# A change to a kernel

A Trainium2 kernel in raw Bass. Each change is traced through the code before it is run; then its result is given, and at the end why.

## The inputs

From the reference program:

~~~python
kernel_name = 'mk_metaformer_d2_conv_nchw256_r2_2eb6fe'
~~~

The reference program's inputs, by name, type and shape:

~~~text
x: float32 [8, 128, 48, 48]
L0_conv_W_f: float32 [32, 128]
L0_conv_b_f: float32 [32]
L0_conv_gamma_f: float32 [32]
L0_conv_beta_f: float32 [32]
L0_conv_mean_f: float32 [32]
L0_conv_var_f: float32 [32]
L0_conv_W_g: float32 [32, 128]
L0_conv_b_g: float32 [32]
L0_conv_gamma_g: float32 [32]
L0_conv_beta_g: float32 [32]
L0_conv_mean_g: float32 [32]
L0_conv_var_g: float32 [32]
L0_conv_W_h: float32 [128, 128]
L0_conv_b_h: float32 [128]
L0_conv_gamma_h: float32 [128]
L0_conv_beta_h: float32 [128]
L0_conv_mean_h: float32 [128]
L0_conv_var_h: float32 [128]
L0_ffn_router_w: float32 [8, 128]
L0_ffn_w1: float32 [8, 128, 128]
L0_ffn_b1: float32 [8, 128]
L0_ffn_w2: float32 [8, 128, 128]
L0_ffn_b2: float32 [8, 128]
L1_conv_w_off: float32 [27, 128, 3, 3]
L1_conv_b_off: float32 [27]
L1_conv_weight: float32 [128, 128, 3, 3]
L1_conv_bias: float32 [128]
L1_conv_gamma: float32 [128]
L1_conv_beta: float32 [128]
L1_ffn_W_gat: float32 [128, 16]
L1_ffn_att_src: float32 [4, 4]
L1_ffn_att_dst: float32 [4, 4]
L1_ffn_b_gat: float32 [16]
L1_ffn_ln_gamma: float32 [16]
L1_ffn_ln_beta: float32 [16]
L1_ffn_W1: float32 [4, 128, 256]
L1_ffn_b1: float32 [4, 256]
L1_ffn_W2: float32 [4, 256, 128]
L1_ffn_b2: float32 [4, 128]
L1_ffn_edge_index: int32 [2, 524288]
~~~

## The kernel

This version passes the check below. Parts that the changes do not touch are left out, as marked.

~~~python
import concourse.bass as bass
from concourse import mybir
from contextlib import ExitStack
F32 = mybir.dt.float32
I32 = mybir.dt.int32
BF16 = mybir.dt.bfloat16
ALU = mybir.AluOpType
ACT = mybir.ActivationFunctionType
AX = mybir.AxisListType
IMAGES, D, SIDE = 8, 128, 48
PIX = SIDE * SIDE
T = IMAGES * PIX
TILE = 128
TILES = T // TILE
CHUNK = 384
TPC = CHUNK // TILE
# ... lines 17 to 20 left out
TAPS = 9
BIG = 1.0e30
class Steps:
    def __init__(self, eng, sem, base=0):
        self.eng, self.sem, self.base, self.n = eng, sem, base, 0
# ... lines 26 to 34 left out
class Core:
    def __init__(self, nc, ctx):
# ... lines 37 to 40 left out
        self.ident = ctx.enter_context(nc.sbuf_tensor("ident", [128, 128], F32))
        self.mean_w = ctx.enter_context(nc.sbuf_tensor("mean_w", [128, 128], F32))
        self.ones = ctx.enter_context(nc.sbuf_tensor("ones", [128, 128], F32))
        self.eps = ctx.enter_context(nc.sbuf_tensor("eps", [128, 2], F32))
        self.open = {}
    def semaphore(self, ctx, name):
        if id(ctx) not in self.open:
            mine = self.open[id(ctx)] = []
            def close():
                self.nc.clear_and_free_semaphores(mine)
                self.nc.all_engine_barrier()
                del self.open[id(ctx)]
            ctx.callback(close)
        handle = self.nc.alloc_semaphore(name=name)
        self.open[id(ctx)].append(handle)
        return handle
def setup(core):
    nc = core.nc
    with ExitStack() as ctx:
        zeroed = core.semaphore(ctx, "zeroed")
        made = core.semaphore(ctx, "made")
        block = ctx.enter_context(nc.Block())
        @block.gpsimd
        def _(pool):
            pool.memset(core.ident[:, :], 0.0).then_inc(zeroed, 1)
            pool.wait_ge(zeroed, 1)
            pool.affine_select(out=core.ident[:, :], in_=core.ident[:, :], compare_op=ALU.not_equal,
                               fill=1.0, base=0, pattern=[[-1, 128]], channel_multiplier=1).then_inc(made, 1)
            pool.wait_ge(made, 1)
        @block.vector
        def _(dve):
            dve.memset(core.mean_w[:, :], 1.0 / D)
            dve.memset(core.ones[:, :], 1.0)
            dve.memset(core.eps[:, 0:1], 1e-6)
            dve.memset(core.eps[:, 1:2], 1e-5)
def normalise(core, name, eps_col, weights, row, rows_to, rows_dma=None):
    nc, X, XN, ps = core.nc, core.X, core.XN, core.psum
    LOT = 4
    LOTS = CHUNKS // LOT
    BANK_V = 7
    spread = lambda b: ps[:, LOT + b % 3, 0:CHUNK]
    with ExitStack() as ctx:
        sem = lambda n: core.semaphore(ctx, f"{name}_{n}")
        sb = lambda n, s: ctx.enter_context(nc.sbuf_tensor(f"{name}_{n}", s, F32))
        sq, diag = sb("sq", [128, LOT, CHUNK]), sb("diag", [128, LOT, TPC, TILE])
        std, rstd = sb("std", [128, LOT, TPC]), sb("rstd", [128, LOT, TPC])
        w = sb("w", [128, row]) if weights is not None else core.ident
        if row:
            xs = sb("xs", [128, LOT, CHUNK])
        if rows_dma:
            rows = sb("rows", [128, LOT, TPC, row])
        w_in, mean_done, xc_done, sq_done, var_done, std_done, rstd_done, diag_done = map(sem, (
            "w_in", "mean", "xc", "sq", "var", "std", "rstd", "diag"))
        spread_done, xn_done, xs_done, rows_done, bank_free = map(sem, (
            "spread", "xn", "xs_done", "rows_done", "bank_free"))
        stored = [sem(f"stored{b}") for b in range(LOT)] if rows_dma else []
        rows_out, rows_free = sem("rows_out"), sem("rows_free")
        n_dma = 4 if rows_dma else 0
        block = ctx.enter_context(nc.Block())
        chunk = lambda n: slice(n * CHUNK, (n + 1) * CHUNK) if isinstance(n, int) else bass.ds(n * CHUNK, CHUNK)
        def lots(eng, ahead, body):
            ahead(0, True)
            with eng.Fori(0, LOTS - 1) as i:
                body(i, False)
            body(LOTS - 1, True)
        @block.sync
        def _(sp):
            if weights is not None:
                sp.dma_start(w[:, :], weights).then_inc(w_in, 16)
                sp.wait_ge(w_in, 16)
            if rows_dma:
                with sp.Fori(0, LOTS) as i:
                    for b in range(LOT):
                        n = i * LOT + b
                        sp.wait_ge(rows_out, n + 1)
                        for dst in rows_dma(n):
                            sp.dma_start(dst, rows[:, b, :, :]).then_inc(stored[b], 16)
                    for b in range(LOT):
                        sp.wait_ge(stored[b], 16 * n_dma * (i + 1))
                        sp.sem_inc(rows_free, 1)
        @block.tensor
        def _(pe):
            if weights is not None:
                pe.wait_ge(w_in, 16)
# ... lines 125 to 133 left out
            def body(i, last):
# ... lines 135 to 144 left out
                for b in range(LOT):
                    n = i * LOT + b
                    pe.wait_ge(diag_done, n + 1)
                    pe.wait_ge(xn_done, n + (LOT, 1, 1, 2)[b])
                    nc.tensor.matmul(spread(b), core.ones[:, :],
                                     diag[:, b, :, :].rearrange("p t k -> p (t k)"),
# ... lines 151 to 164 left out
        def _(dve):
# ... lines 166 to 173 left out
            def body(i, last):
# ... lines 175 to 179 left out
                for b in range(LOT):
                    n = i * LOT + b
                    dve.wait_ge(rstd_done, i + 2)
                    nc.vector.tensor_tensor(
                        diag[:, b, :, :],
                        core.ident[:, :].rearrange("p (a k) -> p a k", a=1).to_broadcast([128, TPC, TILE]),
                        rstd[:, b, :].rearrange("p (t a) -> p t a", a=1).to_broadcast([128, TPC, TILE]),
                        ALU.mult).then_inc(diag_done, 1)
# ... lines 188 to 195 left out
        def _(pool):
            pool.sem_inc(spread_done, LOT)
            def squares(i, first=False):
                for b in range(LOT):
                    n = i * LOT + b
                    pool.wait_ge(xc_done, n + 1)
                    if not first:
                        pool.wait_ge(var_done, n - LOT + 1)
                    pool.tensor_tensor(sq[:, b, :], XN[:, chunk(n)], XN[:, chunk(n)],
                                       ALU.mult).then_inc(sq_done, 1)
            def body(i, last):
                if not last:
                    squares(i + 1)
            lots(pool, squares, body)
        @block.scalar
        def _(act):
# ... lines 212 to 215 left out
            def body(i, last):
# ... lines 217 to 220 left out
                if row:
# ... lines 222 to 225 left out
                    for b in range(LOT):
# ... lines 227 to 234 left out
                        else:
                            tiles = slice(n * TPC, (n + 1) * TPC) if last else bass.ds(n * TPC, TPC)
                            nc.scalar.activation(rows_to[:, tiles, :], src, ACT.Copy).then_inc(bank_free, 1)
            lots(act, lambda i, first: None, body)
def attention(core, p):
# ... lines 240 to 248 left out
    GROUPS = CPI // 2
    GT = TPI // GROUPS
    split_after = {TPC * c + 1: CPI + c + 1 for c in range(CPI - 1)}
    with ExitStack() as ctx:
        sem = lambda n: core.semaphore(ctx, f"at_{n}")
        sb = lambda n, s, d=F32: ctx.enter_context(nc.sbuf_tensor(f"at_{n}", s, d))
# ... lines 255 to 273 left out
        w_in, par, xi_ready, fg_mm, fg_out, h_mm, h_out = map(sem, (
            "w_in", "par", "xi_ready", "fg_mm", "fg_out", "h_mm", "h_out"))
        s_mm, s_max, nmaxT, mrow_done, mrow_in, made = map(sem, (
            "s_mm", "s_max", "nmaxT", "mrow", "mrow_in", "made"))
        st_mm, exp_done, pv_done, add_done, o_done, o_free, steps, m_steps = map(sem, (
            "st_mm", "exp", "pv", "add", "o_done", "o_free", "steps", "m_steps"))
        rest_done, part2_done, stacked, split_done, m_zero = map(sem, (
            "rest", "part2", "stacked", "split", "m_zero"))
        var_ready, sd_ready, scaled, x_done = map(sem, ("var_ready", "sd_ready", "scaled", "x_done"))
        turns = sem("turns")
        M_STEPS = 2 * PARTS + 1
        block = ctx.enter_context(nc.Block())
        @block.sync
        def _(sp):
            for r in range(BLOCKS):
                sp.dma_start(w_f[:, r, :], p["w_f"]).then_inc(w_in, 16)
                sp.dma_start(w_g[:, r, :], p["w_g"]).then_inc(w_in, 16)
                for k, which in enumerate("fg"):
                    for j, q in enumerate(("b", "gamma", "beta", "mean", "var")):
                        sp.dma_start(fg_par[r * DK:(r + 1) * DK, k, j:j + 1],
                                     p[f"{q}_{which}"].rearrange("(c a) -> c a", a=1)).then_inc(w_in, 16)
            sp.dma_start(w_h[:, :], p["w_h"]).then_inc(w_in, 16)
            for j, q in enumerate(("b", "gamma", "beta", "mean", "var")):
                sp.dma_start(h_par[:, j, :], p[f"{q}_h"].rearrange("(a c) -> a c", a=1)
                             .to_broadcast([128, D])).then_inc(w_in, 16)
            sp.wait_ge(w_in, 16 * (12 * BLOCKS + 6))
            with sp.Fori(0, IMAGES) as i:
                for g in range(GROUPS):
# ... lines 302 to 308 left out
                    sp.sem_inc(turns, 1)
        @block.tensor
        def _(pe):
            pe.wait_ge(w_in, 16 * (12 * BLOCKS + 6))
            pe.wait_ge(par, 1)
            with pe.Fori(0, IMAGES) as i:
# ... lines 315 to 321 left out
                def turn_maxima(g):
# ... lines 323 to 325 left out
                    pe.sem_inc(turns, 1)
                    nc.tensor.transpose(ps[0:PARTS * GT, 6, 0:TILE], m_wide[:, g, :],
                                        core.ident[:, :]).then_inc(nmaxT, 1)
# ... lines 329 to 364 left out
                with pe.Fori(0, CPI // 2) as cc:
# ... lines 366 to 368 left out
                    pe.sem_inc(turns, 1)
                    def denominators(half):
                        pe.wait_ge(add_done, (r0 + half + 1) * TPI + RING)
                        nc.tensor.matmul(ps[:, 4 + 2 * half, 0:CHUNK], core.ones[:, :], psum_rows[:, half, :],
                                         start=True, stop=True).then_inc(o_done, 1)
                    for j in range(2 * TPI + LAG):
                        if j < 2 * TPI:
                            half, tile = divmod(j, TPI)
                            pe.wait_ge(exp_done, r0 * TPI + j + 1)
                            for n, stack in enumerate((stack1, stack2)):
                                mm = nc.tensor.matmul(ps[:, j % 3, 0:CHUNK],
                                                      stack[:, 0, tile * TILE:(tile + 1) * TILE],
                                                      stack[:, 1, bass.ds((2 * cc + half) * CHUNK, CHUNK)],
# ... lines 382 to 395 left out
        def _(act):
# ... lines 397 to 401 left out
            with act.Fori(0, IMAGES) as i:
                act.wait_ge(o_free, CPI * i + 2)
                act.activation(xi[:, :, :].rearrange("p r c -> p (r c)"), XN[:, bass.ds(i * PIX, PIX)],
# ... lines 405 to 437 left out
                with act.Fori(0, CPI) as c:
# ... lines 439 to 446 left out
        def _(pool):
# ... lines 448 to 458 left out
            with pool.Fori(0, IMAGES * CPI // 2) as i:
                for half in range(2):
                    r = 2 * i + half
                    here = bass.ds(r * CHUNK, CHUNK)
# ... lines 463 to 467 left out
        def _(dve):
# ... lines 469 to 471 left out
            dve.wait_ge(w_in, 16 * (12 * BLOCKS + 6))
# ... lines 473 to 503 left out
            with dve.Fori(0, IMAGES) as i:
# ... lines 505 to 534 left out
                dve.sem_inc(turns, 1)
                with dve.Fori(0, CPI // 2) as cc:
# ... lines 537 to 566 left out
def route_by_logits(core, logits, gates):
    nc, n = core.nc, 8
    with ExitStack() as ctx:
        sb = lambda k, s: ctx.enter_context(nc.sbuf_tensor(f"r0_{k}", s, F32))
# ... lines 571 to 573 left out
        steps, shifted, exped = (core.semaphore(ctx, f"r0_{k}") for k in ("steps", "shifted", "exped"))
        block = ctx.enter_context(nc.Block())
        wide = lambda a: a.rearrange("p (t e) -> p t e", e=1).to_broadcast([128, TILES, n])
        @block.scalar
        def _(act):
            act.wait_ge(shifted, 1)
            act.activation(logits[:, :, :], logits[:, :, :], ACT.Exp).then_inc(exped, 1)
# ... lines 581 to 600 left out
def experts(core, name, n_exp, gates, w1_d, b1_d, w2_d, b2_d, residual, out=None, saved=None):
# ... lines 602 to 605 left out
    with ExitStack() as ctx:
        sem = lambda k: core.semaphore(ctx, f"{name}_{k}")
        sb = lambda k, s: ctx.enter_context(nc.sbuf_tensor(f"{name}_{k}", s, F32))
# ... lines 609 to 618 left out
        w_in, made, gt_done, gT_mm, gT_out, b_mm, h_mm, h_act, hg_done, x_half, x_done, w2_mm = map(sem, (
            "w_in", "made", "gt", "gT_mm", "gT_out", "b_mm", "h_mm", "h_act", "hg", "x_half", "x_done",
            "w2_mm"))
        gated, turns, split, stored, xn_ready = map(sem, ("gated", "turns", "split", "stored", "xn_ready"))
        image_in = [sem(f"image{b}") for b in range(IMAGES)] if saved is not None else []
        block = ctx.enter_context(nc.Block())
# ... lines 625 to 630 left out
        def _(sp):
            sp.wait_ge(made, MADE)
            sp.dma_start(w1[:, :, :].rearrange("p (e a) f -> p e (a f)", e=n_exp), w1_d).then_inc(w_in, 16)
            sp.dma_start(w2[:, :, :], w2_d).then_inc(w_in, 16)
            sp.dma_start(b1[:, :], b1_d).then_inc(w_in, 16)
            for k in range(PARTS):
                sp.dma_start(b2[k * n_exp:(k + 1) * n_exp, :], b2_d).then_inc(w_in, 16)
# ... lines 638 to 641 left out
            sp.wait_ge(w_in, 96)
# ... lines 643 to 646 left out
            if out is not None:
                with sp.Fori(0, IMAGES) as b:
                    sp.wait_ge(x_done, (b + 1) * CPI + 2)
                    sp.sem_inc(turns, 1)
                    sp.dma_start(out.rearrange("b c n -> c b n")[:, bass.ds(b, 1), :],
                                 X[:, bass.ds(b * PIX, PIX)].rearrange("c (b n) -> c b n", b=1)
# ... lines 653 to 655 left out
        def _(pool):
# ... lines 657 to 668 left out
            def fill(b, n):
                pool.wait_ge(gated, n + 1)
                pool.sem_inc(turns, 1)
                tiles = bass.ds(n * TPC, TPC) if not isinstance(n, int) else slice(n * TPC, (n + 1) * TPC)
# ... lines 673 to 675 left out
            with pool.Fori(0, CHUNKS // LOT) as i:
# ... lines 677 to 679 left out
        def _(pe):
            pe.wait_ge(w_in, 96)
            pe.wait_ge(made, MADE)
            def transpose_gates(b, n):
                pe.wait_ge(gt_done, n + 1)
                pe.wait_ge(gT_out, n + 1)
                for t in range(TPC):
                    tr = nc.tensor.transpose(ps[:, BANK_T, t * TILE:(t + 1) * TILE], gt[:, b, t, :],
                                             core.ident[:, :])
                tr.then_inc(gT_mm, 1)
            transpose_gates(0, 0)
            with pe.Fori(0, CHUNKS // LOT) as i:
                for j in range(LOT * U + 1):
                    if j < LOT * U:
# ... lines 694 to 712 left out
                        nc.tensor.matmul(ps[:, BANK_H + u % 2, 0:CHUNK], w1[:, u, :],
                                         XN[:, bass.ds(n * CHUNK, CHUNK)],
# ... lines 715 to 721 left out
        def _(act):
            act.wait_ge(w_in, 96)
# ... lines 724 to 730 left out
            with act.Fori(0, CHUNKS // LOT) as i:
# ... lines 732 to 743 left out
        def _(dve):
# ... lines 745 to 757 left out
            with dve.Fori(0, CHUNKS // LOT) as i:
                for b in range(LOT):
# ... lines 760 to 768 left out
                    here = bass.ds(n * CHUNK, CHUNK)
# ... lines 770 to 784 left out
PAD = 64
CORNERS = (0, 1, SIDE, SIDE + 1)
def offsets(core, p, om, x_dram, table):
    nc, X, XN, ps = core.nc, core.X, core.XN, core.psum
    K3 = 3 * TAPS
    WIDE = SIDE + 2
    ROWS = CHUNK // SIDE
    with ExitStack() as ctx:
        sem = lambda k: core.semaphore(ctx, f"of_{k}")
        sb = lambda k, s: ctx.enter_context(nc.sbuf_tensor(f"of_{k}", s, F32))
# ... lines 795 to 799 left out
        w_in, zeroed, pad_done, conv_mm, conv_out, t_mm, t_out, saved, turns = map(sem, (
            "w_in", "zeroed", "pad", "conv_mm", "conv_out", "t_mm", "t_out", "saved", "turns"))
        block = ctx.enter_context(nc.Block())
        @block.sync
        def _(sp):
            sp.wait_ge(zeroed, 1)
            for y in range(3):
                sp.dma_start(w[:, y, 0:3, 0:K3], p["w_off"][:, 3 * y:3 * y + 3, :]).then_inc(w_in, 16)
            sp.dma_start(bias[SPAN:SPAN + K3, :], p["b_off"].rearrange("(c a) -> c a", a=1)).then_inc(w_in, 16)
# ... lines 809 to 813 left out
            for c, lo, hi in ends:
                sp.dma_start(table[lo:hi, c * D:(c + 1) * D], zeros[0:hi - lo, :]).then_inc(saved, 16)
            sp.wait_ge(w_in, 64)
            sp.wait_ge(saved, 16 * (IMAGES + len(ends)))
        @block.gpsimd
        def _(pool):
# ... lines 820 to 828 left out
            with pool.Fori(0, IMAGES // 2) as i:
                for b in range(2):
                    img = 2 * i + b
                    pool.wait_ge(conv_mm, (img + 1) * CPI)
                    pool.sem_inc(turns, 1)
                    pool.tensor_copy(padded[:, b, 1:1 + SIDE, 1:1 + SIDE],
                                     XN[:, bass.ds(img * PIX, PIX)].rearrange("p (y x) -> p y x", x=SIDE)
                                     ).then_inc(pad_done, 1)
        @block.tensor
        def _(pe):
            pe.sem_inc(conv_mm, 2 * CPI)
            pe.wait_ge(w_in, 64)
            pe.wait_ge(zeroed, 7)
            with pe.Fori(0, IMAGES // 2) as i:
                for b in range(2):
                    img = 2 * i + b
                    pe.wait_ge(pad_done, img + 1)
                    for c in range(CPI + 1):
# ... lines 847 to 856 left out
                        if c >= 1:
# ... lines 858 to 860 left out
                            pe.sem_inc(turns, 1)
# ... lines 862 to 867 left out
        def _(act):
            act.sem_inc(conv_out, 2)
            act.sem_inc(t_mm, 2)
            act.wait_ge(w_in, 64)
            act.wait_ge(zeroed, 3)
            with act.Fori(0, IMAGES) as img:
                for c in range(CPI):
# ... lines 875 to 878 left out
                    for x, to, of in ((0, 1, 0), (2, 0, 1), (1, 0, 0)):
# ... lines 880 to 883 left out
                        if x == 1:
                            act.activation(dst, src, ACT.Identity, bias=bias[block_rows, :]).then_inc(conv_out, 1)
# ... lines 886 to 888 left out
        def _(dve):
            dve.sem_inc(t_out, 2)
            with dve.Fori(0, IMAGES) as img:
                for c in range(CPI):
                    n = img * CPI + c
                    dve.wait_ge(t_mm, n + 1 + 2)
                    dve.tensor_copy(om[:, bass.ds(n * TPC, TPC), :],
                                    ps[:, 2 + c % 2, 0:TPC * K3].rearrange("p (t k) -> p t k", t=TPC)
                                    ).then_inc(t_out, 1)
def sample_points(core, om, index, corner_w):
    nc = core.nc
    N = TILES * TAPS
    TOP = SIDE - 2
    with ExitStack() as ctx:
        sem = lambda k: core.semaphore(ctx, f"sp_{k}")
        free = core.XN
        part = lambda k: free[:, k * N:(k + 1) * N]
        grid = lambda k: part(k).rearrange("p (t k) -> p t k", k=TAPS)
# ... lines 907 to 912 left out
        ints = ctx.enter_context(nc.sbuf_tensor("sp_ints", [128, TILES, TAPS], I32))
        small = ctx.enter_context(nc.sbuf_tensor("sp_small", [128, 2 * TILES + SIDE - 1], I32))
        made, steps, masked = sem("made"), sem("steps"), sem("masked")
        block = ctx.enter_context(nc.Block())
        @block.gpsimd
        def _(pool):
            pool.iota(small[:, 0:TILES], pattern=[[0, IMAGES], [TILE, TPI]], base=0,
                      channel_multiplier=1).then_inc(made, 1)
            pool.iota(small[:, TILES:2 * TILES], pattern=[[PIX, IMAGES], [0, TPI]], base=PAD,
                      channel_multiplier=0).then_inc(made, 1)
            pool.iota(small[:, 2 * TILES:], pattern=[[SIDE, SIDE - 1]], base=SIDE,
                      channel_multiplier=0).then_inc(made, 1)
        @block.scalar
        def _(act):
            act.activation(mask, om[:, :, 2 * TAPS:], ACT.Sigmoid).then_inc(masked, 1)
        @block.vector
        def _(dve):
# ... lines 930 to 940 left out
            for axis, at, weights in ((0, row, wy), (1, col, wx)):
                for k in range(TAPS):
                    shift = float((k // 3 if axis == 0 else k % 3) - 1)
                    st.mark(dve.tensor_scalar(point[:, :, k:k + 1], wide(at), shift, None, ALU.add))
                st.done()
                st(dve.tensor_tensor(point, point, om[:, :, axis * TAPS:(axis + 1) * TAPS], ALU.add))
                st(dve.tensor_scalar(near, point, 0.0, float(TOP), ALU.max, ALU.min))
                st(dve.tensor_copy(ints[:, :, :], near))
                st(dve.tensor_copy(low, ints[:, :, :]))
                st(dve.tensor_tensor(over, low, near, ALU.is_gt))
                st(dve.tensor_tensor(low, low, over, ALU.subtract))
                st(dve.tensor_tensor(near, point, low, ALU.subtract))
                st(dve.tensor_scalar(far, near, 1.0, None, ALU.subtract))
                for k, dist in enumerate((near, far)):
                    st(dve.scalar_tensor_tensor(out=over, in0=dist, scalar=-1.0, in1=dist, op0=ALU.mult, op1=ALU.max))
                    st(dve.tensor_scalar(over, over, -1.0, 1.0, ALU.mult, ALU.add))
                    st(dve.tensor_scalar(weights[k], over, 0.0, None, ALU.max))
                if axis == 0:
                    st(dve.tensor_scalar(base, low, float(SIDE), None, ALU.mult))
                else:
                    st(dve.tensor_tensor(base, base, low, ALU.add))
            st(dve.tensor_tensor(base, base, wide(start).to_broadcast([128, TILES, TAPS]), ALU.add))
            st(dve.tensor_copy(index[:, :, :], base))
            dve.wait_ge(masked, 1)
            for a in range(2):
                st(dve.tensor_tensor(wy[a], wy[a], mask, ALU.mult))
                for b in range(2):
                    st(dve.tensor_tensor(corner_w[:, :, :, 2 * a + b], wy[a], wx[b], ALU.mult))
def deform(core, p, table, index, corner_w):
    nc, Y, ps = core.nc, core.X, core.psum
    RING = 3
    with ExitStack() as ctx:
        sem = lambda k: core.semaphore(ctx, f"df_{k}")
        sb = lambda k, s, d=F32: ctx.enter_context(nc.sbuf_tensor(f"df_{k}", s, d))
        BUFS = 3
        patches = core.XN[:, 0:BUFS * TAPS * 4 * D].rearrange("p (b k c) -> p b k c", b=BUFS, k=TAPS)
        ibuf = sb("ibuf", [128, BUFS, TAPS], I32)
        at = BUFS * TAPS * 4 * D
        diag = core.XN[:, at:at + RING * 4 * TILE].rearrange("p (r c n) -> p r c n", r=RING, c=4)
        at += RING * 4 * TILE
        blended = core.XN[:, at:at + RING * 3 * TILE].rearrange("p (r k n) -> p r k n", r=RING, k=3)
        w, bias = sb("w", [128, TAPS, D]), sb("bias", [128, 1])
        w_in, i_done, diag_done, tap_mm, blend_out, y_mm, y_out, turns = map(sem, (
            "w_in", "index", "diag", "tap_mm", "blend_out", "y_mm", "y_out", "turns"))
        in_ = [sem(f"in{b}") for b in range(BUFS)]
        block = ctx.enter_context(nc.Block())
        @block.sync
        def _(sp):
            sp.dma_start(w[:, :, :], p["weight"]).then_inc(w_in, 16)
            sp.dma_start(bias[:, :], p["bias"].rearrange("(c a) -> c a", a=1)).then_inc(w_in, 16)
            sp.wait_ge(w_in, 32)
        @block.gpsimd
        def _(pool):
            with pool.Fori(0, TILES // BUFS) as i:
                for b in range(BUFS):
                    t = BUFS * i + b
                    pool.wait_ge(tap_mm, TAPS * (t + 1))
                    pool.sem_inc(turns, 1)
                    pool.tensor_copy(ibuf[:, b, :], index[:, bass.ds(t, 1), :]).then_inc(i_done, 1)
                    pool.wait_ge(i_done, t + 1)
                    pool.sem_inc(turns, 1)
                    for k in range(TAPS):
                        pool.indirect_dma_start(
                            out=patches[:, b, k, :], out_offset=None, in_=table,
                            in_offset=bass.IndirectOffsetOnAxis(ap=ibuf[:, b, k:k + 1], axis=0)).then_inc(in_[b], 16)
        @block.tensor
        def _(pe):
            pe.sem_inc(tap_mm, BUFS * TAPS)
            pe.wait_ge(w_in, 32)
            with pe.Fori(0, TILES // (2 * BUFS)) as i:
                for u in range(2 * BUFS):
                    t = 2 * BUFS * i + u
                    b, o = u % BUFS, u % 2
                    pe.wait_ge(in_[b], 16 * TAPS * (2 * i + u // BUFS + 1))
                    for g in range(4):
                        if g < 3:
                            pe.wait_ge(blend_out, 3 * t + g + 1)
                            for k in range(3 * g, 3 * g + 3):
                                pe.wait_ge(diag_done, TAPS * t + k + 1)
                                for c in range(4):
                                    mm = nc.tensor.matmul(ps[:, g, (k % 3) * TILE:(k % 3 + 1) * TILE],
                                                          patches[:, b, k, c * D:(c + 1) * D], diag[:, k % RING, c, :],
                                                          start=c == 0, stop=c == 3)
                                mm.then_inc(tap_mm, 1)
                        if g == 0:
                            pe.wait_ge(y_out, t + 1)
                        else:
                            pe.wait_ge(blend_out, 3 * t + g + 3)
                            for k in range(3 * g - 3, 3 * g):
                                mm = nc.tensor.matmul(ps[:, 3 + o, 0:TILE], w[:, k, :],
                                                      blended[:, g - 1, k % 3, :],
                                                      start=k == 0, stop=k == TAPS - 1)
                    mm.then_inc(y_mm, 1)
        @block.scalar
        def _(act):
            act.sem_inc(blend_out, 3)
            act.sem_inc(y_out, 2)
            act.wait_ge(w_in, 32)
            with act.Fori(0, TILES // 2) as i:
                for b in range(2):
                    t = 2 * i + b
                    for g in range(3):
                        act.wait_ge(tap_mm, TAPS * t + 3 * g + 3 + BUFS * TAPS)
                        act.wait_ge(y_mm, t + 1)
                        act.activation(blended[:, g, :, :], ps[:, g, 0:3 * TILE].rearrange("p (k n) -> p k n", k=3),
                                       ACT.Copy).then_inc(blend_out, 1)
                    act.wait_ge(y_mm, t + 2)
                    act.activation(Y[:, bass.ds(t * TILE, TILE)], ps[:, 3 + b, 0:TILE], ACT.Identity,
                                   bias=bias[:, :]).then_inc(y_out, 1)
        @block.vector
        def _(dve):
            dve.sem_inc(y_mm, 1)
            with dve.Fori(0, TILES // 2) as i:
                for b in range(2):
                    t = 2 * i + b
                    for k in range(TAPS):
                        dve.wait_ge(tap_mm, TAPS * t + k + 1 + BUFS * TAPS - RING)
                        dve.tensor_tensor(
                            diag[:, k % RING, :, :],
                            core.ident[:, :].rearrange("p (c n) -> p c n", c=1).to_broadcast([128, 4, TILE]),
                            corner_w[:, bass.ds(t, 1), k, :].rearrange("p a (c n) -> p (a c) n", n=1)
                            .to_broadcast([128, 4, TILE]),
                            ALU.mult).then_inc(diag_done, 1)
def batch_norm(core, p, x_dram):
    nc, Y = core.nc, core.X
    LOT = 4
    with ExitStack() as ctx:
        sem = lambda k: core.semaphore(ctx, f"bn_{k}")
        sb = lambda k, s: ctx.enter_context(nc.sbuf_tensor(f"bn_{k}", s, F32))
        stats, agg, par = sb("stats", [128, CHUNKS, 6]), sb("agg", [128, 2]), sb("par", [128, 2])
        scale, shift, old = sb("scale", [128, 1]), sb("shift", [128, 1]), sb("old", [128, LOT, CHUNK])
        p_in, counted, steps, var_done, sd_done, ready, relu_done, x_done = map(sem, (
            "p_in", "counted", "steps", "var", "sd", "ready", "relu", "x"))
        old_in = [sem(f"old{b}") for b in range(LOT)]
        block = ctx.enter_context(nc.Block())
        @block.sync
        def _(sp):
            for j, q in enumerate(("gamma", "beta")):
                sp.dma_start(par[:, j:j + 1], p[q].rearrange("(c a) -> c a", a=1)).then_inc(p_in, 16)
            sp.wait_ge(p_in, 32)
            with sp.Fori(0, CHUNKS // LOT) as i:
                for b in range(LOT):
                    n = LOT * i + b
                    sp.wait_ge(x_done, n + 1)
                    sp.dma_start(old[:, b, :], x_dram[:, bass.ds(n * CHUNK, CHUNK)]).then_inc(old_in[b], 16)
        @block.vector
        def _(dve):
            st = Steps(dve, steps)
            dve.sem_inc(x_done, LOT)
            with dve.Fori(0, CHUNKS) as n:
                dve.bn_stats(stats[:, bass.ds(n, 1), :], Y[:, bass.ds(n * CHUNK, CHUNK)]).then_inc(counted, 1)
# ... lines 1092 to 1100 left out
            with dve.Fori(0, CHUNKS // LOT) as i:
                for b in range(LOT):
                    n = LOT * i + b
                    here = bass.ds(n * CHUNK, CHUNK)
# ... lines 1105 to 1108 left out
        def _(act):
            act.wait_ge(var_done, 1)
            act.activation(scale[:, :], scale[:, :], ACT.Sqrt).then_inc(sd_done, 1)
            act.wait_ge(ready, 1)
            with act.Fori(0, CHUNKS) as n:
                here = bass.ds(n * CHUNK, CHUNK)
                act.activation(Y[:, here], Y[:, here], ACT.Relu, bias=shift[:, :],
                               scale=scale[:, :]).then_inc(relu_done, 1)
def deform_phase(core, p):
    nc = core.nc
    table = nc.dram_tensor("corner_table", (T + PAD, 4 * D), F32, kind="Internal").ap()
    x_dram = nc.dram_tensor("x_saved", (D, T), F32, kind="Internal").ap()
    by_image = x_dram.rearrange("c (b n) -> b c n", b=IMAGES)
    def stores(n):
        for c, back in enumerate(CORNERS):
            yield table[bass.ds(n * CHUNK + PAD - back, CHUNK), c * D:(c + 1) * D] \
                .rearrange("(t p) c -> p t c", p=TILE)
    with ExitStack() as ctx:
        sb = lambda k, s, d=F32: ctx.enter_context(nc.sbuf_tensor(f"dp_{k}", s, d))
        om = sb("om", [128, TILES, 3 * TAPS])
        normalise(core, "ln3", 0, None, D, None, stores)
        offsets(core, p, om, by_image, table)
        index, corner_w = sb("index", [128, TILES, TAPS], I32), sb("corner_w", [128, TILES, TAPS, 4])
        sample_points(core, om, index, corner_w)
        deform(core, p, table, index, corner_w)
# ... lines 1134 to 1136 left out
RUN = 128
# ... lines 1138 to 1142 left out
HEADS, GE = 4, 4
# ... lines 1144 to 1147 left out
def sort_edges(core, edges, x, d, zeroed):
# ... lines 1149 to 1152 left out
    with ExitStack() as ctx:
        sem = lambda k: core.semaphore(ctx, f"so_{k}")
        sign, turn, bits = (ctx.enter_context(nc.sbuf_tensor(f"so_{k}", [128, 8], t))
                            for k, t in (("sign", F32), ("turn", F32), ("bits", I32)))
        loaded, lanes, steps, sorted_, t_mm, t_out, out_ready, stored = map(sem, (
            "loaded", "lanes", "steps", "sorted", "t_mm", "t_out", "out_ready", "stored"))
        block = ctx.enter_context(nc.Block())
# ... lines 1160 to 1164 left out
        def _(pool):
            pool.iota(bits[:, :], pattern=[[0, 8]], base=0, channel_multiplier=1).then_inc(lanes, 1)
            pool.memset(zeros[:, :], 0.0).then_inc(lanes, 1)
        final, outs, cur_of_swap = [], {}, []
        @block.vector
        def _(dve):
# ... lines 1171 to 1180 left out
            src, dst = K[0].bitcast(I32), K[1].bitcast(I32)
            clamped, outside = (core.XN[:, k * WIDTH:(k + 1) * WIDTH].bitcast(I32) for k in (2, 3))
# ... lines 1183 to 1233 left out
            ikeys = keys.bitcast(I32)
            at = 2 * WIDTH
            source = core.XN[:, at:at + WIDTH].bitcast(I32)
            same = core.XN[:, at + WIDTH:at + 2 * WIDTH]
            target = K[1 - cur].bitcast(I32)
# ... lines 1239 to 1251 left out
            dve.tensor_scalar(one(run_target.bitcast(I32)), by_run(target)[:, :, 0:1], -DST_BIAS, T - 1, ALU.add,
                              ALU.min).then_inc(out_ready, 1)
            outs.update(source=source, same=same, first=first, last=last, run_target=run_target.bitcast(I32))
        @block.tensor
        def _(pe):
            for n, cur in enumerate(cur_of_swap):
                pe.wait_ge(sorted_, n + 1)
                for q in range(8):
                    m = 8 * n + q
                    if m >= 4:
                        pe.wait_ge(t_out, m - 3)
                    for t in range(4):
                        tr = nc.tensor.transpose(ps[:, q % 4, t * 128:(t + 1) * 128],
                                                 K[cur][:, (4 * q + t) * 128:(4 * q + t + 1) * 128], core.ident[:, :])
                    tr.then_inc(t_mm, 1)
        @block.scalar
        def _(act):
            for n, cur in enumerate(cur_of_swap):
                for q in range(8):
                    act.wait_ge(t_mm, 8 * n + q + 1)
                    act.activation(K[1 - cur][:, q * 512:(q + 1) * 512], ps[:, q % 4, :], ACT.Copy).then_inc(t_out, 1)
        @block.sync
        def _(sp):
            for k in range(2):
                sp.dma_start(K[k].bitcast(I32), edges[k, :].rearrange("(p f) -> p f", p=128)).then_inc(loaded, 16)
# ... lines 1277 to 1280 left out
            for table in zeroed:
                rows, width = table.shape
                per = rows * width // 128
                flat = table.rearrange("r c -> (r c)").rearrange("(p f) -> p f", p=128)
# ... lines 1285 to 1301 left out
def gather(core, name, table, width, index, tiles, lot, consume, rows=None):
# ... lines 1303 to 1305 left out
    with ExitStack() as ctx:
        sem = lambda k: core.semaphore(ctx, f"{name}_{k}")
# ... lines 1308 to 1311 left out
        block = ctx.enter_context(nc.Block())
        @block.gpsimd
        def _(pool):
            for n in range(lots):
                if n >= 2:
                    pool.wait_ge(used, n - 1)
                for k in range(lot):
                    at = n * lot + k
                    pool.indirect_dma_start(out=rows[:, n % 2, k, :], out_offset=None, in_=table,
                                            in_offset=bass.IndirectOffsetOnAxis(ap=index[:, at:at + 1], axis=0)
                                            ).then_inc(in_[n % 2], 16)
        @block.vector
        def _(dve):
            for n in range(lots):
                dve.wait_ge(in_[n % 2], 16 * lot * (n // 2 + 1))
                consume(dve, n, rows[:, n % 2, :, :], used)
def find_starts(core, d, start, end, repeats):
# ... lines 1329 to 1331 left out
    GROUPS = RUNS // 128
    with ExitStack() as ctx:
        sb = lambda k, s, t=F32: ctx.enter_context(nc.sbuf_tensor(f"fs_{k}", s, t))
        least, iblk = sb("least", [128, N], I32), sb("iblk", [128, N], I32)
# ... lines 1336 to 1338 left out
        lower_lane, same_tile, lower_tile, ones = (sb2("lower_lane", [128, GROUPS, 128]),
                                                   sb2("same_tile", [128, GROUPS, N]),
                                                   sb2("lower_tile", [128, GROUPS, N]), sb2("ones", [128, 128]))
        firsts, ints = sb("firsts", [128, GROUPS]), sb("ints", [128, 2, GROUPS], I32)
        tile_lane, counts = sb("tile_lane", [128, 2, GROUPS]), sb("counts", [128, N])
        icounts = sb("icounts", [128, N], I32)
# ... lines 1345 to 1348 left out
        with ExitStack() as c2:
            sem = lambda k: core.semaphore(c2, f"fs_{k}")
            made, loaded, steps, compared, counted = map(sem, ("made", "loaded", "steps", "compared", "counted"))
            block = c2.enter_context(nc.Block())
            @block.sync
            def _(sp):
                sp.dma_start(firsts[:, :], d["first"].rearrange("(p g) -> p g", p=128)).then_inc(loaded, 16)
                sp.wait_ge(loaded, 16)
            @block.gpsimd
            def _(pool):
                pool.iota(least[:, :], pattern=[[TILE, N]], base=DST_BIAS, channel_multiplier=1).then_inc(made, 1)
                pool.memset(next_lane[:, :], 0.0).then_inc(made, 1)
                pool.memset(wrap[:, :], 0.0).then_inc(made, 1)
                pool.wait_ge(made, 3)
                pool.affine_select(out=next_lane[:, :], in_=next_lane[:, :], compare_op=ALU.not_equal, fill=1.0,
                                   base=-1, pattern=[[-1, 128]], channel_multiplier=1).then_inc(made, 1)
                pool.affine_select(out=wrap[:, :], in_=wrap[:, :], compare_op=ALU.not_equal, fill=1.0,
                                   base=127, pattern=[[-1, 128]], channel_multiplier=128).then_inc(made, 1)
                pool.iota(icounts[:, :], pattern=[[1, N]], base=0, channel_multiplier=0).then_inc(made, 1)
                pool.memset(ones[:, :], 1.0).then_inc(made, 1)
            @block.tensor
            def _(pe):
                pe.wait_ge(compared, 3)
                pe.wait_ge(made, 7)
                for g in range(GROUPS):
                    nc.tensor.matmul(ps[:, 0, 0:N], lower_lane[:, g, :], same_tile[:, g, :],
                                     start=g == 0, stop=False)
                    mm = nc.tensor.matmul(ps[:, 0, 0:N], ones[:, :], lower_tile[:, g, :],
                                          start=False, stop=g == GROUPS - 1)
                mm.then_inc(counted, 1)
            @block.vector
            def _(dve):
# ... lines 1381 to 1386 left out
                st(dve.tensor_scalar(lane, firsts[:, :].bitcast(I32), ID_BITS, None, ALU.logical_shift_right))
# ... lines 1388 to 1415 left out
            def _(pe):
                pe.wait_ge(placed, 1)
                nc.tensor.matmul(ps[:, 0, 0:SPAN], next_lane[:, :], pos[:, 0:SPAN], start=True, stop=False)
                nc.tensor.matmul(ps[:, 0, 0:SPAN], wrap[:, :], pos[:, 1:SPAN + 1],
                                 start=False, stop=True).then_inc(moved, 1)
# ... lines 1421 to 1438 left out
            def _(sp):
                sp.wait_ge(copied, 5)
                sp.dma_start(d["pairs"].rearrange("(p a) -> p a", a=1), iblk[127:128, 0:1]).then_inc(pairs_out, 16)
                sp.wait_ge(pairs_out, 16)
def index_phase(core, edges, x, start, end, repeats, zeroed):
    nc = core.nc
    shapes = dict(keys=(EDGES, F32), source=(EDGES, I32), same=(EDGES, F32), first=(RUNS, F32), last=(RUNS, F32),
                  run_target=(RUNS, I32), pairs=(1, I32))
# ... lines 1447 to 1463 left out
def source_tables(core, p, t, feats, tgt_score, start, end, xn_dram):
    nc, XN = core.nc, core.XN
    LOT = 8
    with ExitStack() as ctx:
        sem = lambda k: core.semaphore(ctx, f"st_{k}")
        sb = lambda k, s, d=F32: ctx.enter_context(nc.sbuf_tensor(f"st_{k}", s, d))
        rows, prod = sb("rows", [128, TILES, SRC_ROW]), sb("prod", [128, TILES, HF])
        att = sb("att", [128, 2, HF])
        where, empty, place = sb("where", [128, TILES]), sb("empty", [128, TILES]), sb("place", [128, TILES], I32)
        ibuf, sbuf = sb("ibuf", [128, 2, LOT], I32), sb("sbuf", [128, 2, LOT, HEADS])
        loaded, steps, made, ready, stored, saved, turns, i_done, spare = map(sem, (
# ... lines 1475 to 1477 left out
        block = ctx.enter_context(nc.Block())
        @block.sync
        def _(sp):
            for k, q in enumerate(("att_src", "att_dst")):
                sp.dma_start(att[:, k, :], p[q].rearrange("(a h) e -> a (h e)", a=1).to_broadcast([128, HF])
                             ).then_inc(loaded, 16)
            for b in range(IMAGES):
                here = slice(b * PIX, (b + 1) * PIX)
                sp.dma_start(xn_dram[:, here], XN[:, here]).then_inc(saved, 16)
            sp.wait_ge(ready, 1)
            sp.dma_start(t["sources"].rearrange("(t p) c -> p t c", p=TILE), rows[:, :, :]).then_inc(stored, 16)
            sp.dma_start(t["targets"].rearrange("(t p) c -> p t c", p=TILE), tgt_score[:, :, :]).then_inc(stored, 16)
            sp.wait_ge(loaded, 32)
            sp.wait_ge(saved, 16 * IMAGES)
            sp.wait_ge(stored, 32)
        @block.gpsimd
        def _(pool):
            pool.iota(place[:, :], pattern=[[TILE, TILES]], base=EDGES, channel_multiplier=1).then_inc(made, 1)
            with pool.Fori(0, TILES // LOT // 2) as i:
                for b in range(2):
                    pool.wait_ge(i_done, 2 * i + b + 1)
                    pool.sem_inc(turns, 1)
                    for k in range(LOT):
                        pool.indirect_dma_start(
                            out=t["placed"], out_offset=bass.IndirectOffsetOnAxis(ap=ibuf[:, b, k:k + 1], axis=0),
                            in_=sbuf[:, b, k, :], in_offset=None).then_inc(placed_in[b], 16)
                for b in range(2):
                    pool.wait_ge(placed_in[b], 16 * LOT * (i + 1))
                    pool.sem_inc(freed, 1)
        @block.vector
        def _(dve):
# ... lines 1509 to 1527 left out
            with dve.Fori(0, TILES // LOT // 2) as i:
                for b in range(2):
# ... lines 1530 to 1532 left out
                    dve.tensor_copy(ibuf[:, b, :], place[:, here]).then_inc(spare, 1)
                    dve.wait_ge(spare, n + 1)
                    dve.tensor_copy(sbuf[:, b, :, :], tgt_score[:, here, :]).then_inc(i_done, 1)
def edge_states(core, d, t):
    nc = core.nc
    with ExitStack() as ctx:
        sem = lambda k: core.semaphore(ctx, f"es_{k}")
        sb = lambda k, s, d_=F32: ctx.enter_context(nc.sbuf_tensor(f"es_{k}", s, d_))
# ... lines 1541 to 1546 left out
        ibuf, rbuf = sb("ibuf", [128, 2, RUN], I32), sb("rbuf", [128, 2], I32)
        steps, used, in_rows, act_in, act_out, l_done, turns, zero = map(sem, (
# ... lines 1549 to 1552 left out
        block = ctx.enter_context(nc.Block())
# ... lines 1554 to 1561 left out
        def _(sp):
            with sp.Fori(0, pairs(sp)) as i:
                for b in range(2):
                    s = 2 * i + b
                    one = bass.ds(s, 1)
                    sp.wait_ge(used, s + 1)
                    sp.dma_start(ibuf[:, b:b + 1, :], blocks(d["source"])[:, one, :]).then_inc(idx_in[b], 16)
                    sp.dma_start(rbuf[:, b:b + 1].rearrange("p (s a) -> p s a", a=1), of_run[:, one, :]
                                 ).then_inc(idx_in[b], 16)
                    sp.dma_start(same[:, b:b + 1, :], blocks(d["same"])[:, one, :]).then_inc(edge_in[b], 16)
                    sp.dma_start(A[:, b:b + 1, :, :], placed[:, one, :, :]).then_inc(edge_in[b], 16)
        @block.scalar
        def _(act):
            with act.Fori(0, pairs(act)) as i:
                for b in range(2):
                    s = 2 * i + b
                    for k, x in enumerate((w, decay)):
                        act.wait_ge(act_in, 2 * s + k + 1)
                        act.activation(x, x, ACT.Exp).then_inc(act_out, 1)
                    act.wait_ge(l_done, s + 1)
                    act.dma_start(states[:, bass.ds(s, 1), :, :], L[:, b:b + 1, :, :]).then_inc(l_out[b], 16)
                    act.dma_start(ends[:, bass.ds(s, 1), :], L[:, b:b + 1, RUN - 1, :]).then_inc(l_out[b], 16)
                    act.wait_ge(l_out[b], 32 * (i + 1))
                    act.sem_inc(l_free, 1)
        @block.gpsimd
        def _(pool):
            with pool.Fori(0, pairs(pool)) as i:
                for b in range(2):
# ... lines 1590 to 1593 left out
                    pool.sem_inc(turns, 1)
                    pool.indirect_dma_start(
                        out=A[:, b, 0, :], out_offset=None, in_=t["targets"],
                        in_offset=bass.IndirectOffsetOnAxis(ap=rbuf[:, b:b + 1], axis=0)).then_inc(first_in[b], 16)
                    for f in range(RUN):
                        pool.indirect_dma_start(
                            out=G[:, b, f, :], out_offset=None, in_=t["sources"],
                            in_offset=bass.IndirectOffsetOnAxis(ap=ibuf[:, b, f:f + 1], axis=0)
# ... lines 1602 to 1654 left out
def stitch_runs(core, d, t):
    nc, ps = core.nc, core.psum
    ROWS = HEADS + HF
    with ExitStack() as ctx:
        sem = lambda k: core.semaphore(ctx, f"sr_{k}")
        sb = lambda k, s, d_=F32: ctx.enter_context(nc.sbuf_tensor(f"sr_{k}", s, d_))
# ... lines 1661 to 1666 left out
        loaded, ends_in, steps, tops_done, t_mm, t_out, act_in, act_out, done, b_mm, b_out, stored = map(sem, (
            "loaded", "ends_in", "steps", "tops", "t_mm", "t_out", "act_in", "act_out", "done", "b_mm", "b_out",
            "stored"))
        block = ctx.enter_context(nc.Block())
        @block.sync
        def _(sp):
            sp.dma_start(ends[:, :, :], t["ends"].rearrange("(s p) c -> p s c", p=128)).then_inc(ends_in, 16)
            for k, x in (("first", first), ("last", last)):
                sp.dma_start(x[:, :], d[k].rearrange("(a r) -> a r", a=1).to_broadcast([ROWS, RUNS])
                             ).then_inc(loaded, 16)
            sp.wait_ge(b_out, 2 * BLOCKS // 4)
            sp.dma_start(t["carry"].rearrange("(s p) c -> p s c", p=128), out[:, :, :]).then_inc(stored, 16)
            sp.wait_ge(stored, 16)
            sp.wait_ge(loaded, 32)
            sp.wait_ge(ends_in, 16)
# ... lines 1682 to 1747 left out
def edge_ends(core, start, end, at_end, before, has):
    nc = core.nc
    with ExitStack() as ctx:
        sb = lambda k, s, d_=F32: ctx.enter_context(nc.sbuf_tensor(f"ee_{k}", s, d_))
        pos = sb("pos", [128, TILES])
        steps = core.semaphore(ctx, "ee_steps")
        block = ctx.enter_context(nc.Block())
        @block.vector
        def _(dve):
            st = Steps(dve, steps)
            st(dve.tensor_scalar(pos[:, :], end[:, :], -1.0, 0.0, ALU.add, ALU.max))
            st(dve.tensor_copy(at_end[:, :], pos[:, :]))
            st(dve.tensor_scalar(before[:, :], at_end[:, :], RUN.bit_length() - 1, None, ALU.logical_shift_right))
            st(dve.tensor_copy(pos[:, :], before[:, :]))
            st(dve.tensor_scalar(has[:, 1, :], pos[:, :], float(RUN), None, ALU.mult))
            st(dve.tensor_tensor(has[:, 1, :], start[:, :], has[:, 1, :], ALU.is_lt))
            st(dve.tensor_tensor(has[:, 0, :], start[:, :], end[:, :], ALU.is_lt))
            st(dve.tensor_tensor(has[:, 1, :], has[:, 1, :], has[:, 0, :], ALU.mult))
            st(dve.tensor_scalar(pos[:, :], pos[:, :], -1.0, 0.0, ALU.add, ALU.max))
            st(dve.tensor_copy(before[:, :], pos[:, :]))
def graph_gates(core, p, t, feats, tgt_score, has, repeats, at_run, carried, gates):
    nc = core.nc
    carve = Carver(core.XN)
    with ExitStack() as ctx:
        sem = lambda k: core.semaphore(ctx, f"gg_{k}")
        sb = lambda k, s, d_=F32: ctx.enter_context(nc.sbuf_tensor(f"gg_{k}", s, d_))
# ... lines 1774 to 1780 left out
        loaded, steps, act_in, act_out = map(sem, ("loaded", "steps", "act_in", "act_out"))
        block = ctx.enter_context(nc.Block())
        @block.sync
        def _(sp):
            flat = {"att_src": p["att_src"].rearrange("h e -> (h e)")}
            for k, q in enumerate(("att_src", "b_gat", "ln_gamma", "ln_beta")):
                v = flat.get(q, p[q])
                sp.dma_start(par[:, k, :], v.rearrange("(a c) -> a c", a=1).to_broadcast([128, HF])
                             ).then_inc(loaded, 16)
            sp.dma_start(tail_row[:, :], t["sources"][T - 1:T, :].to_broadcast([128, SRC_ROW])).then_inc(loaded, 16)
            sp.wait_ge(loaded, 80)
        @block.scalar
        def _(act):
            act.wait_ge(act_in, 1)
            for n, x in enumerate((m0, m1, m2, m3)):
                act.activation(x, x, ACT.Exp).then_inc(act_out, 1)
            act.wait_ge(act_in, 2)
            act.activation(var, var, ACT.Sqrt, bias=core.eps[:, 1:2]).then_inc(act_out, 1)
            act.wait_ge(act_in, 3)
            act.activation(second, second, ACT.Exp).then_inc(act_out, 1)
# ... lines 1801 to 1906 left out
        core = Core(nc, ctx)
# ... lines 1908 to 1942 left out
~~~

## The check

Each version is built for the chip and then run in the instruction-level simulator with its race detector on. The run must end, and the outputs must be finite and agree with the reference within bounds. A version can fail by a data race, a semaphore race, a deadlock, NaN or inf, wrong values, a read of memory that it has not written, or a refusal by the build. The simulator fills memory that was never written with NaN and refuses most reads of bytes that still belong to an earlier tile. The race detector takes semaphore waits and drains, with what follows from them, as order. Queue order serves between TensorE's matmuls and transposes, except in the row-tile case below; on another engine it does not order a compute instruction's write after an earlier compute instruction's read, whatever the distance. It also counts as data races, when nothing orders them, two engines on one PSUM bank and 32-partition quadrant, reads included; two matmuls from different row tiles of one tiling mode into one bank and quadrant; and two Pool instructions in which different Q7 cores both read or both write the same 16 partitions, the cores being counted from each operand's start partition. A wait on an engine's compute instruction covers its earlier compute instructions. Most reads of SBUF or PSUM bytes last written under another tensor's name are refused, padding included.

## Change 1, to the kernel above

~~~diff
--- before.py
+++ after.py
@@ -73,6 +73,13 @@
             dve.memset(core.ones[:, :], 1.0)
             dve.memset(core.eps[:, 0:1], 1e-6)
             dve.memset(core.eps[:, 1:2], 1e-5)
+        @block.scalar
+        def _(act):
+            act.wait_ge(made, 1)
+            act.activation(core.ident[:, :], core.ident[:, :], ACT.Identity, accum_out=core.ones[:, 0:1]).then_inc(made, 1)
+            act.wait_ge(made, 2)
+            act.activation(core.ones[:, 0:1], core.ones[:, 0:1], ACT.Ln).then_inc(made, 1)
+            act.wait_ge(made, 3)
 def normalise(core, name, eps_col, weights, row, rows_to, rows_dma=None):
     nc, X, XN, ps = core.nc, core.X, core.XN, core.psum
     LOT = 4
~~~

### Trace

1. The diff has one hunk, in `setup`. It adds a `@block.scalar` body with five lines: a wait on `made` for 1; an Identity ACTIVATE that reads and rewrites `core.ident[:, :]` in place and writes its accumulator output to `core.ones[:, 0:1]`, raising `made`; a wait for 2; an in-place Ln ACTIVATE on `core.ones[:, 0:1]`, raising `made`; a wait for 3. It touches the SBUF tensors `ident` [128,128] and `ones` [128,128], and the semaphore `made`. There is no PSUM, no DMA and no new allocation.

2. Values of `made`. Pool raises it to 1 after `affine_select`; the Scalar engine raises it to 2 and then 3. Is any wait met by different increments? Pool's `pool.wait_ge(made, 1)` may be reached when `made` is 1, 2 or 3. The second and third increments come only after `act.wait_ge(made, 1)`, so the first increment is always Pool's. Wait 2 needs the Identity increment, and wait 3 the Ln increment. Each threshold has one chain that can reach it, so the waits are unambiguous.

3. The clear of `made`. `core.semaphore` registers `close`, which runs after the Block exits, since the block was entered later on the same `ExitStack`. The last increment is followed by `act.wait_ge(made, 3)` on the Scalar queue, so that engine leaves the block only after it. Pool's wait for 1 precedes its own block end. The build of Block is not printed, but the passing version relies on the same exit before `clear_and_free_semaphores(mine)`, and here all increments are waited on by their own engine.

4. `ident`. Pool memsets it, waits on `zeroed`, and `affine_select` sets the diagonal to 1.0, raising `made`. Scalar waits on 1, so the Identity read is ordered after the write. Pool touches `ident` no more. The in-place ACTIVATE reads and writes the same addresses element by element with func Identity, and returns 0.0 and 1.0 unchanged. Later readers sit after the block, and `wait_ge(made, 3)` covers the write.

5. `ones`. The Vector body holds `dve.memset(core.ones[:, :], 1.0)`, which writes all 128 columns, column 0 among them. It carries no `then_inc`. The Vector body has no wait and no increment at all: four memsets, to `mean_w`, `ones` and two columns of `eps`. The Scalar body writes `core.ones[:, 0:1]` through `accum_out`, then reads and writes it in Ln. Which line orders the two engines? `act.wait_ge(made, 1)` waits on Pool's `affine_select`, and before it Pool waits only on `zeroed`, which Pool itself raised. No chain leads from the Vector memset to `made`.

6. Could something else give that order? The block's entry comes before both, and its exit after both; neither separates one body from the other. Pool's two instructions would probably take longer than two Vector memsets, so the memset may well finish first in time, but elapsed time is not an order for the detector. The Trainium skill's architecture page states that the engines run in parallel and synchronise only through semaphores, and that unsynchronised access to the same memory is a real hazard. So the Vector write of `ones[:, 0:1]` and the Scalar `accum_out` write are unordered write against write, on 128 partitions × 4 bytes.

7. Inside the Scalar body: the Identity's accumulator write and the Ln read are separated by `act.wait_ge(made, 2)`, which the Identity raises. If the accumulator read is a second part of the instruction, the increment follows its completion.

8. Values, if the memset lands first. Each row of `ident` sums to 1.0, so `accum_out` is 1.0, and Ln(1.0) is 0, or close to it. `core.ones[:, 0:1]` then holds about 0 in place of 1.0. `ones` is the stationary operand in `matmul(spread(b), core.ones[:, :], ...)`: column 0 of it sets output partition 0, so the spread of rstd in partition 0 becomes about 0 and channel 0 is zeroed in every `normalise`. The attention denominators use `core.ones` too, so partition 0 of those would be about 0, and a reciprocal of it may be inf or huge; the lines that consume it are left out. If the memset landed last, the values would be right.

9. Legality. ACTIVATE takes SBUF operands and an accumulator output; Identity appears elsewhere with `bias`, and Ln is in the list of functions. fp32 operands are aligned. No refusal follows from the printed lines.

10. Weighing. Two faults lie on `core.ones[:, 0:1]`: an unordered Vector memset against Scalar accesses in `setup`, and a damaged column that spoils values or gives inf downstream. The first is met in the opening block, holds on every schedule since no semaphore links the two, and comes before any output. The forecast is a data race.

Verdict before the run: it fails with a data race (chance of passing: 3 in 100).

### Result

The version failed with a data race.

~~~text
RaceCondition: Single-core race (core 0)
WRITE(ones) without proper synchronization with prior op WRITE(ones) which is DVE instruction #2, but this WRITE is only synchronized with DVE instructions through #0.
Prior Instruction I-61 : DVE Memset out=[dt.float32@ones_set:[[128, 128], [1, 128]]] mode=Const constant=1065353216 
Current Instruction I-67 : ACT Activation wait:S[made]>=1 out=[dt.float32@ident_set:[[128, 128], [1, 128]], dt.float32@ones_set:[[128, 128], [1, 1]]] in=[dt.float32@ident_set:[[128, 128], [1, 128]], 0, 1, 0] func=ActivationFunctionType.Identity  update:S[made]++1
~~~

## Trying a fix

Step 5 found it: DVE instruction #2 is the memset of `ones`, I-61, and I-67 is the Identity's `accum_out`. A repair must order the two and, by step 8, leave column 0 at 1.0, so the memset has to follow the Ln.

~~~diff
--- before.py
+++ after.py
@@ -71,4 +71,5 @@
         def _(dve):
             dve.memset(core.mean_w[:, :], 1.0 / D)
+            dve.wait_ge(made, 3)
             dve.memset(core.ones[:, :], 1.0)
             dve.memset(core.eps[:, 0:1], 1e-6)
~~~

The wait for 3 covers the Identity and the Ln, so the memset is ordered after every Scalar access to `ones` and restores 1.0 in column 0. Scalar waits on no Vector instruction, so no cycle arises, and `made` ends at 3 as before. What remains is whether the simulator takes the in-place Identity with its accumulator output and the Ln; I-67 was at least decoded. A pass is likely. Chance of passing: 92 in 100.

The patched version passed the check.

The run confirms that `dve.wait_ge(made, 3)` orders the memset after both Scalar writes and that column 0 ends right; the patched version was not run on a chip. It cures the fault. "Has to follow the Ln" is too strong: a scratch tensor for `accum_out` and the Ln would also do. The Ln's result is overwritten, and the `ones` memset now waits for Pool's `affine_select` and Scalar's work. The two `eps` memsets, which need no such order, wait too because they stand behind it.

## Why change 1 failed

The rule is the check's: accesses by two engines to the same SBUF bytes, at least one of them a write, need order from waits or drains or from what follows from them. The memset also stands in the passing kernel. There nothing else in that block touches `ones`; the printed readers come later, after `close` has run `all_engine_barrier()`.

A chip would be exposed too: engines run in parallel there, and unsynchronised access to one memory is a real hazard. If the memset lands last, column 0 ends at 1.0; if the Scalar writes land last, it holds about Ln(1.0) = 0 (not run).

The trace in hindsight. Step 5 decided it and holds. Step 6's remark on Pool taking longer is a guess about time, and the step itself refuses to rest on it. Step 3 leans on the unprinted `Block`, and step 8 on left-out consumers of `spread` and of the denominators. The second fault named in step 8, column 0 turned to about 0, cannot arise in the patched version, where the memset writes last; its effect was not run. Step 9's finding that both ACTIVATEs are legal is borne out, since the patched version keeps them and passed.

To carry over. When a change adds a second engine's read or write of a buffer that an existing compute instruction initialises in the same block, trace the semaphore it waits on back to its increments and check that the initialising instruction itself, or a later compute instruction or drain of its engine, is among them or their predecessors. An earlier instruction of that engine is not enough. Order the other way, with the initialising engine waiting for the new access, also removes the race. If neither order is there, decide which access must come last before adding the wait.
